# A change to a kernel

A Trainium2 kernel in raw Bass. Each change is traced through the code before it is run; then its result is given, and at the end why.

## The inputs

From the reference program:

~~~python
kernel_name = 'mk_conv_attn_hybrid_d2_conv_nchw128_r2_8d187c'
~~~

The reference program's inputs, by name, type and shape:

~~~text
x: float32 [4, 64, 32, 32]
L0_conv_gamma: float32 [64]
L0_conv_beta: float32 [64]
L0_conv_W_in: float32 [256, 64]
L0_conv_conv_w: float32 [128, 1, 4]
L0_conv_conv_b: float32 [128]
L0_conv_W_x: float32 [36, 128]
L0_conv_W_dt: float32 [128, 4]
L0_conv_b_dt: float32 [128]
L0_conv_A_log: float32 [128, 16]
L0_conv_D_skip: float32 [128]
L0_conv_W_out: float32 [64, 128]
L0_conv_W_p: float32 [64, 64]
L0_conv_b_p: float32 [64]
L0_conv_s1: float32 [1]
L0_conv_s2: float32 [1]
L1_attn_Wq: float32 [64, 64]
L1_attn_Wk: float32 [64, 64]
L1_attn_Wv: float32 [64, 64]
L1_ffn_ffn_w1: float32 [33, 19, 64, 256]
L1_ffn_ffn_b1: float32 [33, 19, 256]
L1_ffn_ffn_w2: float32 [33, 19, 256, 64]
L1_ffn_ffn_b2: float32 [33, 19, 64]
L1_ffn_wq: float32 [33, 19, 64, 64]
L1_ffn_wk: float32 [33, 19, 64, 64]
L1_ffn_wv: float32 [33, 19, 64, 64]
L1_ffn_wo: float32 [33, 19, 64, 64]
L1_ffn_attn_mask: bool [33, 19]
L1_ffn_ffn_mask: bool [33, 19]
~~~

## The kernel

This version passes the check below. Parts that the changes do not touch are left out, as marked.

~~~python
import concourse.bass as bass
from concourse import mybir
from contextlib import ExitStack
FP32 = mybir.dt.float32
BF16 = mybir.dt.bfloat16
I32 = mybir.dt.int32
U32 = mybir.dt.uint32
U8 = mybir.dt.uint8
ALU = mybir.AluOpType
ACT = mybir.ActivationFunctionType
AX = mybir.AxisListType
B, C, L = 4, 64, 1024
DI, NS, DR = 128, 16, 4
NSEQ = 2 * B
NSTEP, NOPS, HID = 33, 19, 256
XW = L + 4
HALF = 512
T2C = 2 * L
VW = 66
EPS = 1e-5
SCALE = float(C) ** -0.5
IDN, PAIR, CEN, MEAN, CAUS, SELV, IOTA = 0, 128, 256, 384, 512, 640, 672
CONSTW = IOTA + 72
MASKW = -(-NSTEP * NOPS // 4)
def atleast(eng, sem, value):
    if not isinstance(value, int) or value > 0:
        eng.wait_ge(sem, value)
def settle(eng, sem, value, passed):
    eng.wait_ge(sem, value)
    eng.sem_inc(passed, 1)
def build_prepare(nc, w, inp):
    ctx = ExitStack()
    with ctx:
        def sb(name, shape, dt=FP32):
            return ctx.enter_context(nc.sbuf_tensor(name, shape, dt))
        def sem(name):
            return ctx.enter_context(nc.semaphore(name))
# ... lines 38 to 41 left out
        NCA, NCB, NG, NBC, NDT, NO, NP, NQ, NK, NV, NX = range(11)
# ... lines 43 to 54 left out
        pw = [ctx.enter_context(nc.psum_tensor(f"pw{i}", [128, HALF], FP32)) for i in range(2)]
        pg = pw[0]
        pd = [ctx.enter_context(nc.psum_tensor(f"pd_{i}", [128, L], FP32)) for i in range(2)]
        pv = ctx.enter_context(nc.psum_tensor("pv", [128, L], FP32))
# ... lines 59 to 73 left out
        def _(sp):
            xd = inp["x"].rearrange("b c h w -> c b (h w)")
            sp.dma_start(xx[0:C, :].rearrange("c (b t) -> c b t", b=B), xd).then_inc(x_in, 16)
            xg = inp["x"].rearrange("b (g j) h w -> j g b (h w)", j=8)
            for j in range(8):
                sp.dma_start(xx[C + 8 * j:C + 8 * j + 8, :].rearrange("g (b t) -> g b t", b=B),
                             xg[j, :, :, :]).then_inc(x_in, 16)
            sp.dma_start(win[:, :, :], inp["W_in"].rearrange("(j d) c -> d j c", j=2)).then_inc(w_in, 16)
            sp.dma_start(conv_w[:, :], inp["conv_w"].rearrange("d a k -> d (a k)")).then_inc(w_in, 16)
            for half in range(2):
                sp.dma_start(w["gam"][C * half:C * half + C, :], inp["gamma"].rearrange("(c a) -> c a", a=1)).then_inc(w_in, 16)
                sp.dma_start(w["bet"][C * half:C * half + C, :], inp["beta"].rearrange("(c a) -> c a", a=1)).then_inc(w_in, 16)
            for r in range(2):
                sp.dma_start(w["xst"][C * r:C * r + C, :].rearrange("c (p t) -> c p t", p=2),
                             inp["x"].rearrange("(p r) c h w -> r c p (h w)", r=2)[r, :, :, :]).then_inc(xst_in, 16)
            sp.wait_ge(xst_in, 32)
        @block.gpsimd
        def _(pool):
            nc.gpsimd.memset(nat[:, :, :], 0.0).then_inc(zeroed, 1)
            nc.gpsimd.memset(w["eps"][:, :], EPS).then_inc(zeroed, 1)
            nc.gpsimd.memset(w["xs"][:, :], 0.0).then_inc(zeroed, 1)
            pool.wait_ge(zeroed, 1)
            for i, name in ((0, "s1"), (1, "s2")):
                pool.dma_start(w["scol"][:, i:i + 1], inp[name].rearrange("(a c) -> a c", a=1).broadcast_to((128, 1))).then_inc(pool_w_in, 16)
            pool.dma_start(mask_words[:, 0, :], inp["attn_mask"].rearrange("(a w) -> a w", a=1)).then_inc(pool_w_in, 16)
            pool.dma_start(mask_words[:, 1, :], inp["ffn_mask"].rearrange("(a w) -> a w", a=1)).then_inc(pool_w_in, 16)
            for r in range(2):
                s = slice(C * r, C * r + C)
                for slot, name in ((NP, "W_p"), (NQ, "Wq"), (NK, "Wk"), (NV, "Wv")):
                    pool.dma_start(nat[s, slot, s], inp[name]).then_inc(pool_w_in, 16)
                pool.dma_start(w["bp"][s, :], inp["b_p"].rearrange("(c a) -> c a", a=1)).then_inc(pool_w_in, 16)
            n = NSTEP * NOPS
            nc.gpsimd.memset(w["code"][:, n:], 1000.0).then_inc(code_chain, 1)
            pool.wait_ge(cst_in, 16)
            pool.wait_ge(pool_w_in, 16 * 14)
            nc.gpsimd.tensor_copy(flags[:, :, :], mask_bytes[:, :, 0:NSTEP * NOPS]).then_inc(code_chain, 1)
            pool.wait_ge(code_chain, 2)
            nc.gpsimd.tensor_scalar(flags[:, 1, :], flags[:, 1, :], 2.0, None, ALU.mult).then_inc(code_chain, 1)
            pool.wait_ge(code_chain, 3)
            nc.gpsimd.tensor_tensor(flags[:, 0, :], flags[:, 0, :], flags[:, 1, :], ALU.add).then_inc(code_chain, 1)
            pool.wait_ge(code_chain, 4)
            nc.gpsimd.tensor_scalar(flags[:, 1, :], flags[:, 0, :], 0.0, 1000.0, ALU.is_equal, ALU.mult).then_inc(code_chain, 1)
            pool.wait_ge(code_chain, 5)
            nc.gpsimd.tensor_tensor(flags[:, 0, :], flags[:, 0, :], flags[:, 1, :], ALU.add).then_inc(code_chain, 1)
            pool.wait_ge(code_chain, 6)
            nc.gpsimd.tensor_tensor(w["code"][:, 0:n].rearrange("a (b o) -> a b o", o=NOPS),
                                    flags[:, 0, :].rearrange("a (b o) -> a b o", o=NOPS),
                                    cst[0:1, IOTA:IOTA + NSTEP].unsqueeze(2).broadcast_to((1, NSTEP, NOPS)), ALU.add).then_inc(code_chain, 1)
        @block.scalar
        def _(act):
            act.dma_start(cst[:, :], inp["consts"]).then_inc(cst_in, 16)
            act.wait_ge(zeroed, 1)
            for j, row in ((0, 0), (2, 64), (3, 96), (1, 32)):
                act.dma_start(nat[row:row + 32, NBC, :], inp["W_x"][DR:DR + 32, :]).then_inc(act_w_in, 16)
            act.dma_start(nat[0:DR, NX, :], inp["W_x"][0:DR, :]).then_inc(act_w_in, 16)
            act.dma_start(nat[:, NDT, 0:DR], inp["W_dt"]).then_inc(act_w_in, 16)
            act.dma_start(nat[0:C, NO, :], inp["W_out"]).then_inc(act_w_in, 16)
            act.dma_start(a_log[:, :], inp["A_log"]).then_inc(act_w_in, 16)
            act.dma_start(w["cb"][:, :], inp["conv_b"].rearrange("(d a) -> d a", a=1)).then_inc(act_w_in, 16)
            act.dma_start(w["bdt"][:, :], inp["b_dt"].rearrange("(d a) -> d a", a=1)).then_inc(act_w_in, 16)
            act.dma_start(w["dsk"][:, :], inp["D_skip"].rearrange("(d a) -> d a", a=1)).then_inc(act_w_in, 16)
            act.wait_ge(gn_chain, 4)
            act.wait_ge(zeroed, 2)
            nc.scalar.activation(gdev[:, :], gdev[:, :], ACT.Ln, bias=w["eps"][:, :]).then_inc(gsd_done, 1)
            act.wait_ge(gsd_done, 1)
            nc.scalar.activation(grs[:, :], gdev[:, :], ACT.Exp, scale=-0.5).then_inc(grs_done, 1)
            def square(b):
                act.wait_ge(dev_done, b + 1)
                atleast(act, var_done, b - 1)
                nc.scalar.activation(sq[b % 2][:, :], pd[b % 2][:, :], ACT.Square).then_inc(sq_done, 1)
            def log(b):
                act.wait_ge(var_done, b + 1)
                nc.scalar.activation(sd[b][:, :], pv[:, :], ACT.Ln, bias=w["eps"][:, :]).then_inc(sd_done, 1)
            square(0)
            for b in range(B):
                if b + 1 < B:
                    square(b + 1)
                log(b)
            act.wait_ge(act_w_in, 16 * 11)
            nc.scalar.activation(a_log[:, :], a_log[:, :], ACT.Exp).then_inc(a_exp, 1)
            act.wait_ge(sd_done, B)
            nc.scalar.activation(sd[0][:, :], sd[0][:, :], ACT.Exp, scale=-0.5).then_inc(rs_done, 1)
            act.wait_ge(w_in, 16 * 6)
            act.wait_ge(zeroed, 3)
            for b in range(B):
                if b + 1 < B:
                    nc.scalar.activation(sd[b + 1][:, :], sd[b + 1][:, :], ACT.Exp, scale=-0.5).then_inc(rs_done, 1)
                act.wait_ge(zt_done, b + 1)
                plain, shuffled = b * XW, (B + b) * XW
                nc.scalar.activation(w["xs"][C:128, plain + 4:plain + 4 + L], zt[b][0:C, :], ACT.Identity,
                                     bias=w["bet"][0:C, :], scale=w["gam"][0:C, :])
                nc.scalar.activation(w["xs"][0:C, shuffled + 3:shuffled + 3 + L], zt[b][C:128, :], ACT.Identity,
                                     bias=w["bet"][C:128, :], scale=w["gam"][C:128, :]).then_inc(act_x, 1)
# ... lines 167 to 189 left out
            def group_normed(b):
                atleast(dve, dev_done, b - 1)
                nc.vector.tensor_scalar(z0[b % 2][:, :], xx[:, b * L:(b + 1) * L], gstat[:, 0, b:b + 1], grs[:, b:b + 1],
                                        ALU.subtract, ALU.mult).then_inc(z0_done, 1)
            def keep(b):
                dve.wait_ge(sq_done, b + 1)
                nc.vector.tensor_copy(zt[b][:, :], pd[b % 2][:, :]).then_inc(dev_out, 1)
# ... lines 197 to 200 left out
                if b + 2 < B:
                    group_normed(b + 2)
            dve.wait_ge(w_in, 16 * 6)
            dve.wait_ge(zeroed, 1)
            for slot, lo, hi in ((NCA, 3, 2), (NCB, 1, 0)):
                for part, tap in ((0, lo), (1, hi)):
                    nc.vector.tensor_scalar(nat[:, slot, C * part:C * part + C], win[:, 0, :],
                                            conv_w[:, tap:tap + 1], None, ALU.mult).then_inc(scaled, 1)
            nc.vector.tensor_copy(nat[:, NG, 0:C], win[:, 1, :]).then_inc(scaled, 1)
            def turned_out(n):
                slot, to, by = turns[n]
                dve.wait_ge(turned, n + 1)
                nc.vector.tensor_scalar(to[:, :], pw[n % 2][:, 0:128], by, None, ALU.mult).then_inc(weight_out, 1)
            dve.wait_ge(zeroed, 3)
            for b in range(B):
                turned_out(2 * b)
                turned_out(2 * b + 1)
                if turns[2 * b][1] is wpT:
                    dve.wait_ge(weight_out, 2 * b + 1)
                    nc.vector.tensor_scalar(wpg[:, :], wpT[:, :], w["gam"][:, :], None, ALU.mult).then_inc(wpg_done, 1)
                dve.wait_ge(rs_done, b + 1)
                dve.wait_ge(dev_out, b + 1)
                nc.vector.tensor_tensor(zt[b][:, :], zt[b][:, :], sd[b][:, :], ALU.mult).then_inc(zt_done, 1)
                dve.wait_ge(zt_done, b + 1)
                plain, shuffled = b * XW, (B + b) * XW
                nc.vector.tensor_scalar(w["xs"][0:C, plain + 3:plain + 3 + L], zt[b][0:C, :], w["gam"][0:C, :],
                                        w["bet"][0:C, :], ALU.mult, ALU.add).then_inc(dve_x, 1)
                nc.vector.tensor_scalar(w["xs"][C:128, shuffled + 4:shuffled + 4 + L], zt[b][C:128, :], w["gam"][C:128, :],
                                        w["bet"][C:128, :], ALU.mult, ALU.add).then_inc(dve_x, 1)
            turned_out(8)
            turned_out(9)
            dve.wait_ge(turned, len(turns) + 1)
            nc.vector.tensor_scalar(w["wdt"][:, :], pw[0][:, 0:128], 0.5, None, ALU.mult).then_inc(weight_out, 1)
            dve.wait_ge(wp_centred, 1)
            nc.vector.tensor_copy(w["wp"][:, :], pd[0][:, 0:128])
            nc.vector.tensor_tensor(w["bp"][:, :], w["bp"][:, :], pd[0][:, 128:129], ALU.add)
            dve.wait_ge(a_exp, 1)
            nc.vector.tensor_scalar(w["aneg"][:, :], a_log[:, :], -1.0, None, ALU.mult)
            nc.vector.tensor_scalar(w["hcb"][:, :], w["cb"][:, :], 0.5, None, ALU.mult)
        @block.tensor
        def _(pe):
            pe.wait_ge(cst_in, 16)
            pe.wait_ge(aggr_done, B)
            nc.tensor.matmul(pg[:, 0:2 * B], cst[:, PAIR:PAIR + 128], mv[:, :, :].rearrange("p b s -> p (b s)"),
                             start=True, stop=True).then_inc(pair_done, 1)
            def deviations(b):
                pe.wait_ge(z0_done, b + 1)
                atleast(pe, dev_out, b - 1)
                atleast(pe, sq_done, b - 1)
                for h in range(2):
                    last = nc.tensor.matmul(pd[b % 2][:, h * HALF:(h + 1) * HALF], cst[:, CEN:CEN + 128],
                                            z0[b % 2][:, h * HALF:(h + 1) * HALF], start=True, stop=True)
                last.then_inc(dev_done, 1)
            def variances(b):
                pe.wait_ge(sq_done, b + 1)
                atleast(pe, sd_done, b)
                for h in range(2):
                    last = nc.tensor.matmul(pv[:, h * HALF:(h + 1) * HALF], cst[:, MEAN:MEAN + 128],
                                            sq[b % 2][:, h * HALF:(h + 1) * HALF], start=True, stop=True)
                last.then_inc(var_done, 1)
            deviations(0)
            for b in range(B):
                if b + 1 < B:
                    deviations(b + 1)
                variances(b)
            pe.wait_ge(scaled, 5)
            pe.wait_ge(act_w_in, 16 * 11)
            pe.wait_ge(pool_w_in, 16 * 14)
            for n, (slot, _, _) in enumerate(turns):
                atleast(pe, weight_out, n - 1)
                nc.tensor.transpose(pw[n % 2][:, 0:128], nat[:, slot, :], cst[:, IDN:IDN + 128]).then_inc(turned, 1)
            pe.wait_ge(wpg_done, 1)
            nc.tensor.matmul(pd[0][:, 0:128], cst[:, CEN:CEN + 128], wpg[:, :], start=True, stop=True)
            nc.tensor.matmul(pd[0][:, 128:129], wpT[:, :], w["bet"][:, :], start=True, stop=True).then_inc(wp_centred, 1)
            pe.wait_ge(weight_out, len(turns))
            nc.tensor.matmul(pw[0][:, 0:128], nat[:, NX, :], wdtT[:, :], start=True, stop=True).then_inc(turned, 1)
def build_scan(nc, w, inp):
    ctx = ExitStack()
    with ctx:
        def sb(name, shape, dt=FP32):
            return ctx.enter_context(nc.sbuf_tensor(name, shape, dt))
        def ps(name, shape):
            return ctx.enter_context(nc.psum_tensor(name, shape, FP32))
        def sem(name):
            return ctx.enter_context(nc.semaphore(name))
        u2 = [sb(f"u2_{i}", [DI, L]) for i in range(2)]
        gate = [sb(f"gate_{i}", [DI, L]) for i in range(2)]
        dt = [sb(f"dt_{i}", [DI, L]) for i in range(2)]
        dtu = [sb(f"dtu_{i}", [DI, L]) for i in range(2)]
        bc3 = [sb(f"bc3_{i}", [128, L], BF16) for i in range(2)]
        yg = [sb(f"yg_{i}", [DI, L]) for i in range(2)]
        da = [sb(f"da_{i}", [DI, L]) for i in range(2)]
        cc = [sb(f"cc_{i}", [DI, L]) for i in range(2)]
        hh = [sb(f"hh_{i}", [DI, L]) for i in range(2)]
        hc = [sb(f"hc_{i}", [DI, L]) for i in range(2)]
        th, xb = sb("th", [DI, L]), sb("xb", [DI, L])
        th2, xb2 = sb("th2", [DI, L]), sb("xb2", [DI, L])
        ex, one = sb("ex", [DI, L]), sb("one", [DI, L])
        ln, rl = sb("ln", [DI, L]), sb("rl", [DI, L])
        rest, yt = sb("rest", [128, L]), sb("yt", [DI, L])
        pb = [ps(f"pb_{i}", [DI, L]) for i in range(2)]
        pc = ps("pc", [DI, HALF])
        px = ps("px", [128, HALF])
        py = ps("py", [DI, L])
        b_full, c_full, c_out = sem("b_full"), sem("c_full"), sem("c_out")
        dbu_done, da_done, scan_done = sem("dbu_done"), sem("da_done"), sem("scan_done")
        hc_done, hc_used, y_free, yg_done = sem("hc_done"), sem("hc_used"), sem("y_free"), sem("yg_done")
        px_full, px_free = sem("px_full"), sem("px_free")
        u_done, g_done, e_done, one_done, lost_done, part_done, l_done, dt_done, dtu_done = (
            sem("u_done"), sem("g_done"), sem("e_done"), sem("one_done"), sem("lost_done"), sem("part_done"),
            sem("l_done"), sem("dt_done"), sem("dtu_done"))
        bc1_done, bc_chain = sem("bc1_done"), sem("bc_chain")
        xm_done, stacked = sem("xm_done"), sem("stacked")
        res_scaled, res_added, ysum_done, act_passed = sem("res_scaled"), sem("res_added"), sem("ysum_done"), sem("act_passed")
        res2 = sb("res2", [128, HALF])
        BC_OPS = 3
        PIECES = 8
        ident, xs = w["cst"][:, IDN:IDN + 128], w["xs"]
        def half(h):
            return slice(h * HALF, (h + 1) * HALF)
        def use(q, piece, out_before):
            return PIECES * q + piece + 2 * out_before
        def kinds(q):
            return (0, 2, 3, 1) if isinstance(q, int) and q == 0 else (0, 1, 2, 3)
        def place(q, kind, h):
            return 2 * kinds(q).index(kind) + h
        def bank(q, piece):
            return pc if isinstance(q, int) and q == 0 and piece % 2 else px
        block = ctx.enter_context(nc.Block())
        pool_passed = sem("pool_passed")
        def pe_piece(pe, q, b, s, out_before, piece):
            kind, h, par = kinds(q)[piece // 2], piece % 2, s
            k = use(q, piece, out_before)
            early = isinstance(q, int) and q == 0
            px = bank(q, piece)
            atleast(pe, px_free, k - 1 if early and kinds(q)[(piece - 1) // 2] != 3 else k)
            at = (s * B + b) * XW + h * HALF
            if kind == 0:
                nc.tensor.matmul(px[:, :], w["wca"][:, :], xs[:, bass.ds(at + 3, HALF)], start=True, stop=False)
                last = nc.tensor.matmul(px[:, :], w["wcb"][:, :], xs[:, bass.ds(at + 1, HALF)], start=False, stop=True)
            elif kind == 1:
                last = nc.tensor.matmul(px[:, :], w["wg"][:, :], xs[:, bass.ds(at + 3, HALF)], start=True, stop=True)
            else:
                pe.wait_ge(u_done, 2 * q + h + 1)
                last = nc.tensor.matmul(px[:, :], (w["wdt"] if kind == 2 else w["wbc"])[:, :], u2[par][:, half(h)],
                                        start=True, stop=True)
            last.then_inc(px_full, 1)
        def pe_b(pe, u, n, par, q):
            if n == 0:
                pe.wait_ge(bc_chain, BC_OPS * (q + 1))
            atleast(pe, scan_done, u - 1)
            for h in range(2):
                last = nc.tensor.matmul(pb[n % 2][:, half(h)], w["sel"][:, n, :], bc3[par][:, half(h)], start=True, stop=True)
            last.then_inc(b_full, 1)
        def pe_c(pe, u, n, par, h):
            atleast(pe, c_out, 2 * u + h)
            if isinstance(u, int) and u == 0 and h == 0:
                pe.wait_ge(px_free, PIECES)
            nc.tensor.matmul(pc[:, :], w["sel"][:, NS + n, :], bc3[par][:, half(h)], start=True, stop=True).then_inc(c_full, 1)
        def pe_sum(pe, u, n, q, h):
            if h == 0:
                pe.wait_ge(hc_done, u + 1)
            if n == 0:
                atleast(pe, y_free, 2 * q - 1 + h)
            nc.tensor.matmul(py[:, half(h)], ident, hc[n % 2][:, half(h)], start=(n == 0), stop=(n == NS - 1)).then_inc(hc_used, 1)
        def pe_out(pe, b, h, k):
            atleast(pe, px_free, k)
            pe.wait_ge(ysum_done, b + 1)
            pe.wait_ge(res_added, 2 * b + 2)
            nc.tensor.matmul(px[:, :], w["wo"][:, :], yg[0][:, half(h)], start=True, stop=False)
            nc.tensor.matmul(px[:, :], ident, w["xm"][:, bass.ds(b * L + h * HALF, HALF)], start=False, stop=True).then_inc(px_full, 1)
        def pe_last_out(pe, b, k):
            pe.wait_ge(px_free, k)
            pe.wait_ge(c_out, 2 * NS * NSEQ)
            pe.wait_ge(res_added, 2 * b + 2)
            pe.wait_ge(yg_done, 2 * b + 1)
            for h, bank in ((0, px), (1, pc)):
                nc.tensor.matmul(bank[:, :], ident, w["xm"][:, b * L + h * HALF:b * L + (h + 1) * HALF], start=True, stop=False)
                nc.tensor.matmul(bank[:, :], w["wo"][:, :], yg[0][:, half(h)], start=False, stop=False)
            for h, bank in ((0, px), (1, pc)):
                pe.wait_ge(yg_done, 2 * b + 2 + h)
                nc.tensor.matmul(bank[:, :], w["wo"][:, :], yg[1][:, half(h)], start=False, stop=True).then_inc(px_full, 1)
        def pe_units(pe, b, s, first=False, nxt=None, out=None):
            q, par = 2 * b + s, s
            for n in range(NS):
                u = NS * q + n
                m = (n - 2) % NS
                late = not (first and n < 2)
                pe_c(pe, u, n, par, 0)
                if late:
                    pe_sum(pe, u - 2, m, q if n >= 2 else q - 1, 0)
                if n < NS - 1:
                    pe_b(pe, u + 1, n + 1, par, q)
                elif nxt:
                    pe_b(pe, u + 1, 0, nxt[1], q + 1)
                pe_c(pe, u, n, par, 1)
                if late:
                    pe_sum(pe, u - 2, m, q if n >= 2 else q - 1, 1)
                if nxt and 1 <= n <= PIECES:
                    pe_piece(pe, 2 * nxt[0] + nxt[1], *nxt, n - 1)
                if out and n in (9, 10):
                    pe_out(pe, out[0], n - 9, out[1] + n - 9)
        @block.tensor
        def _(pe):
            for piece in range(PIECES):
                pe_piece(pe, 0, 0, 0, 0, piece)
            pe_b(pe, 0, 0, 0, 0)
            pe_units(pe, 0, 0, first=True, nxt=(0, 1, 0))
            with pe.Fori(0, B - 1) as b:
                pe_units(pe, b, 1, nxt=(b + 1, 0, b))
                pe_units(pe, b + 1, 0, nxt=(b + 1, 1, b), out=(b, use(2 * b + 4, 0, b)))
            b = B - 1
            pe_units(pe, b, 1)
            u = NS * NSEQ
            for back in (2, 1):
                for h in range(2):
                    pe_sum(pe, u - back, NS - back, NSEQ - 1, h)
            pe_last_out(pe, b, use(NSEQ, 0, b))
        def act_piece(act, q, par, out_before, piece):
            kind, h = kinds(q)[piece // 2], piece % 2
            px = bank(q, piece)
            k = use(q, piece, out_before)
            act.wait_ge(px_full, k + 1)
            if kind == 0:
                atleast(act, u_done, 2 * q + h - 1)
                nc.scalar.activation(th[:, half(h)], px[:, :], ACT.Tanh, bias=w["hcb"][:, :], scale=0.5)
                nc.scalar.activation(xb[:, half(h)], px[:, :], ACT.Identity, bias=w["cb"][:, :]).then_inc(px_free, 1)
            elif kind == 1:
                atleast(act, g_done, 2 * q + h - 1)
                nc.scalar.activation(th2[:, half(h)], px[:, :], ACT.Tanh, scale=0.5)
                nc.scalar.activation(xb2[:, half(h)], px[:, :], ACT.Identity).then_inc(px_free, 1)
            elif kind == 2:
                atleast(act, dt_done, q)
                nc.scalar.activation(ex[:, half(h)], px[:, :], ACT.Abs, bias=w["bdt"][:, :])
                nc.scalar.activation(rl[:, half(h)], px[:, :], ACT.Relu, bias=w["bdt"][:, :]).then_inc(px_free, 1)
            else:
                nc.scalar.activation(bc3[par][:, half(h)], px[:, :], ACT.Copy).then_inc(bc1_done, 1)
        def act_one(act, q, out_before, h):
            act.wait_ge(px_free, use(q, place(q, 2, h), out_before) + 1)
            nc.scalar.activation(ex[:, half(h)], ex[:, half(h)], ACT.Exp, scale=-1.0).then_inc(e_done, 1)
            act.wait_ge(e_done, 2 * q + h + 1)
            nc.scalar.activation(one[:, half(h)], ex[:, half(h)], ACT.Identity, bias=1.0).then_inc(one_done, 1)
        def act_ln(act, q):
            act.wait_ge(one_done, 2 * q + 2)
            nc.scalar.activation(ln[:, :], one[:, :], ACT.Ln).then_inc(l_done, 1)
        def act_exp(act, u, n, par, q):
            if n == 0:
                act.wait_ge(dt_done, q + 1)
            atleast(act, scan_done, u - 1)
            nc.scalar.activation(da[n % 2][:, :], dt[par][:, :], ACT.Exp, scale=w["aneg"][:, n:n + 1]).then_inc(da_done, 1)
        def act_c(act, u, n, h):
            act.wait_ge(c_full, 2 * u + h + 1)
            if h == 0:
                atleast(act, hc_done, u - 1)
            nc.scalar.activation(cc[n % 2][:, half(h)], pc[:, :], ACT.Copy).then_inc(c_out, 1)
        def act_out(act, b, h, k, bank=px):
            if isinstance(k, int):
                act.wait_ge(px_full, k + 1)
            else:
                settle(act, px_full, k + 1, act_passed)
            nc.scalar.activation(w["xm"][0:C, bass.ds(b * L + h * HALF, HALF)], bank[0:C, :], ACT.Copy).then_inc(px_free, 1)
        def act_residual(act, b, h):
            if h:
                settle(act, res_added, 2 * b + h, act_passed)
            for i, to in ((0, w["xm"][:, bass.ds(b * L + h * HALF, HALF)]), (1, res2[:, :])):
                last = nc.scalar.activation(to, xs[:, bass.ds((i * B + b) * XW + 3 + h * HALF, HALF)], ACT.Copy,
                                            scale=w["scol"][:, i:i + 1])
            last.then_inc(res_scaled, 1)
        def act_units(act, b, s, nxt=None, out=None):
            q, par = 2 * b + s, s
            for n in range(NS):
                u = NS * q + n
                act_c(act, u, n, 0)
                if nxt and 2 <= n <= PIECES + 1:
                    act_piece(act, 2 * nxt[0] + nxt[1], nxt[1], nxt[2], n - 2)
                if out and n in (10, 11):
                    act_out(act, out[0], n - 10, out[1] + n - 10)
                if s == 1 and n in (12, 14):
                    act_residual(act, b, (n - 12) // 2)
                act_c(act, u, n, 1)
                if n < NS - 1:
                    act_exp(act, u + 1, n + 1, par, q)
                elif nxt:
                    act_exp(act, u + 1, 0, nxt[1], q + 1)
                if nxt and n in (6, 7):
                    act_one(act, 2 * nxt[0] + nxt[1], nxt[2], n - 6)
                if nxt and n == 10:
                    act_ln(act, 2 * nxt[0] + nxt[1])
        @block.scalar
        def _(act):
            for piece in range(PIECES):
                if piece == 6:
                    act_ln(act, 0)
                act_piece(act, 0, 0, 0, piece)
                if piece in (2, 3):
                    act_one(act, 0, 0, piece - 2)
            act_exp(act, 0, 0, 0, 0)
            act_units(act, 0, 0, nxt=(0, 1, 0))
            with act.Fori(0, B - 1) as b:
                act_units(act, b, 1, nxt=(b + 1, 0, b))
                act_units(act, b + 1, 0, nxt=(b + 1, 1, b), out=(b, use(2 * b + 4, 0, b)))
            b = B - 1
            act_units(act, b, 1)
            for h in range(2):
                act_out(act, b, h, use(NSEQ, 0, b) + h, (px, pc)[h])
            act.drain().then_inc(xm_done, 1)
        def dve_piece(dve, q, par, out_before, piece):
            kind, h = kinds(q)[piece // 2], piece % 2
            px = bank(q, piece)
            k = use(q, piece, out_before)
            if kind == 0:
                dve.wait_ge(px_free, k + 1)
                atleast(dve, yg_done, q - 1)
                nc.vector.scalar_tensor_tensor(u2[par][:, half(h)], th[:, half(h)], 1.0, xb[:, half(h)],
                                               ALU.add, ALU.mult).then_inc(u_done, 1)
            elif kind == 1:
                dve.wait_ge(px_free, k + 1)
                atleast(dve, yg_done, q - 1)
                nc.vector.scalar_tensor_tensor(gate[par][:, half(h)], th2[:, half(h)], 1.0, xb2[:, half(h)],
                                               ALU.add, ALU.mult).then_inc(g_done, 1)
            elif kind == 3:
                dve.wait_ge(bc1_done, 2 * q + h + 1)
                if h == 0:
                    atleast(dve, bc_chain, BC_OPS * q)
                nc.vector.tensor_tensor(rest[64:128, half(h)], px[64:128, :], bc3[par][64:128, half(h)],
                                        ALU.subtract).then_inc(px_free, 1)
        def dve_lost(dve, q):
            dve.wait_ge(one_done, 2 * q + 2)
            nc.vector.scalar_tensor_tensor(ex[:, :], one[:, :], 1.0, ex[:, :], ALU.subtract, ALU.subtract).then_inc(lost_done, 1)
        def dve_parts(dve, q, par, out_before):
            dve.wait_ge(px_free, use(q, place(q, 3, 1), out_before) + 1)
            base = BC_OPS * q
            nc.vector.tensor_copy(bc3[par][64:128, :], rest[64:128, :]).then_inc(bc_chain, 1)
            dve.wait_ge(bc_chain, base + 1)
            nc.vector.tensor_tensor(rest[96:128, :], rest[96:128, :], bc3[par][96:128, :], ALU.subtract).then_inc(bc_chain, 1)
            dve.wait_ge(bc_chain, base + 2)
            nc.vector.tensor_copy(bc3[par][96:128, :], rest[96:128, :]).then_inc(bc_chain, 1)
        def dve_dt(dve, q, par):
            dve.wait_ge(l_done, q + 1)
            dve.wait_ge(part_done, q + 1)
            atleast(dve, da_done, NS * (q - 1))
            nc.vector.tensor_tensor(dt[par][:, :], ln[:, :], rl[:, :], ALU.add).then_inc(dt_done, 1)
        def dve_dtu(dve, q, par):
            dve.wait_ge(dt_done, q + 1)
            atleast(dve, dbu_done, NS * (q - 1))
            nc.vector.tensor_tensor(dtu[par][:, :], dt[par][:, :], u2[par][:, :], ALU.mult).then_inc(dtu_done, 1)
        def dve_unit(dve, u, n, par, q):
            dve.wait_ge(b_full, u + 1)
            if n == 0:
                dve.wait_ge(dtu_done, q + 1)
            nc.vector.tensor_tensor(pb[n % 2][:, :], pb[n % 2][:, :], dtu[par][:, :], ALU.mult).then_inc(dbu_done, 1)
            dve.wait_ge(da_done, u + 1)
            dve.wait_ge(dbu_done, u + 1)
            atleast(dve, hc_done, u - 1)
            nc.vector.tensor_tensor_scan(hh[n % 2][:, :], da[n % 2][:, :], pb[n % 2][:, :], 0.0,
                                         ALU.mult, ALU.add).then_inc(scan_done, 1)
        def dve_y(dve, q, s, h):
            dve.wait_ge(hc_used, 2 * NS * (q + 1) - 1 + h)
            if h == 0:
                atleast(dve, yg_done, q)
            nc.vector.scalar_tensor_tensor(yt[:, half(h)], u2[s][:, half(h)], w["dsk"][:, :], py[:, half(h)],
                                           ALU.mult, ALU.add).then_inc(y_free, 1)
        def dve_units(dve, b, s, nxt=None, prev=None):
            q, par = 2 * b + s, s
            for n in range(NS):
                u = NS * q + n
                if prev and n == 2:
                    for h in range(2):
                        dve_y(dve, q - 1, prev[1], h)
                dve_unit(dve, u, n, par, q)
                if nxt:
                    qn = 2 * nxt[0] + nxt[1]
                    if 3 <= n <= 6:
                        dve_piece(dve, qn, nxt[1], nxt[2], n - 3)
                    if n in (8, 9):
                        dve_piece(dve, qn, nxt[1], nxt[2], n - 2)
                    if n == 8:
                        dve_lost(dve, qn)
                    if n == 10:
                        dve_parts(dve, qn, nxt[1], nxt[2])
                    if n == 12:
                        dve_dt(dve, qn, nxt[1])
                    if n == 13:
                        dve_dtu(dve, qn, nxt[1])
        @block.vector
        def _(dve):
            for piece in range(PIECES - 2):
                dve_piece(dve, 0, 0, 0, piece)
                if piece == 3:
                    dve_lost(dve, 0)
            dve_parts(dve, 0, 0, 0)
            dve_dt(dve, 0, 0)
            dve_dtu(dve, 0, 0)
            for piece in (PIECES - 2, PIECES - 1):
                dve_piece(dve, 0, 0, 0, piece)
            dve_units(dve, 0, 0, nxt=(0, 1, 0))
            with dve.Fori(0, B - 1) as b:
                dve_units(dve, b, 1, nxt=(b + 1, 0, b), prev=(b, 0))
                dve_units(dve, b + 1, 0, nxt=(b + 1, 1, b), prev=(b, 1))
            b = B - 1
            dve_units(dve, b, 1, prev=(b, 0))
            for h in range(2):
                dve_y(dve, NSEQ - 1, 1, h)
                dve.wait_ge(y_free, 2 * NSEQ - 1 + h)
                nc.vector.tensor_tensor(yg[1][:, half(h)], yt[:, half(h)], gate[1][:, half(h)], ALU.mult).then_inc(yg_done, 1)
        def pool_hc(pool, u, n):
            pool.wait_ge(scan_done, u + 1)
            pool.wait_ge(c_out, 2 * u + 2)
            atleast(pool, hc_used, 2 * (u - 1))
            nc.gpsimd.tensor_tensor(hc[n % 2][:, :], hh[n % 2][:, :], cc[n % 2][:, :], ALU.mult).then_inc(hc_done, 1)
        def pool_dt(pool, q):
            settle(pool, lost_done, q + 1, pool_passed)
            nc.gpsimd.tensor_tensor(rl[:, :], rl[:, :], ex[:, :], ALU.subtract).then_inc(part_done, 1)
        def pool_gate(pool, q, s, b):
            pool.wait_ge(y_free, 2 * q + 2)
            atleast(pool, px_free, use(2 * b + 2, 0, b - 1) + 2 if not isinstance(b, int) or b > 0 else 0)
            nc.gpsimd.tensor_tensor(yg[s][:, :], yt[:, :], gate[s][:, :], ALU.mult).then_inc(yg_done, 1)
        def pool_ysum(pool, q):
            pool.wait_ge(yg_done, q + 1)
            nc.gpsimd.tensor_tensor(yg[0][:, :], yg[0][:, :], yg[1][:, :], ALU.add).then_inc(ysum_done, 1)
        def pool_residual(pool, b, h):
            settle(pool, res_scaled, 2 * b + h + 1, pool_passed)
            at = w["xm"][:, bass.ds(b * L + h * HALF, HALF)]
            nc.gpsimd.tensor_tensor(at, at, res2[:, :], ALU.add).then_inc(res_added, 1)
        def pool_units(pool, b, s, nxt=None, prev=None):
            q = 2 * b + s
            for n in range(NS):
                pool_hc(pool, NS * q + n, n)
                if prev and n == 2:
                    pool_gate(pool, q - 1, prev[1], prev[0])
                if prev and n == 5 and prev[1] == 1:
                    pool_ysum(pool, q - 1)
                if nxt and n == 8:
                    pool_dt(pool, 2 * nxt[0] + nxt[1])
                if s == 1 and n in (12, 14):
                    pool_residual(pool, b, (n - 12) // 2)
        @block.gpsimd
        def _(pool):
            pool_dt(pool, 0)
            pool_units(pool, 0, 0, nxt=(0, 1, 0))
            with pool.Fori(0, B - 1) as b:
                pool_units(pool, b, 1, nxt=(b + 1, 0, b), prev=(b, 0))
                pool_units(pool, b + 1, 0, nxt=(b + 1, 1, b), prev=(b, 1))
            pool_units(pool, B - 1, 1, prev=(B - 1, 0))
        @block.sync
        def _(sp):
            xm = w["xm"][0:C, :].rearrange("c (p r t) -> c r p t", p=2, r=2)
            xm2 = w["xm2"][:, :].rearrange("c (p t) -> c p t", p=2)
            sp.wait_ge(px_free, use(2 * B, 0, B - 2) + 2)
            sp.dma_start(xm2[0:C, :, :], xm[:, 0, :, :]).then_inc(stacked, 16)
            sp.dma_start(xm2[C:128, 0, :], xm[:, 1, 0, :]).then_inc(stacked, 16)
            sp.wait_ge(xm_done, 1)
            sp.dma_start(xm2[C:128, 1, :], xm[:, 1, 1, :]).then_inc(stacked, 16)
            sp.wait_ge(stacked, 48)
class Attention:
    GRP = T2C // 128
    def __init__(self, nc, ctx, w, causal):
        tag = "l1_" if causal else "ex_"
        def sb(name, shape):
            return ctx.enter_context(nc.sbuf_tensor(tag + name, shape, FP32))
        def ps(name, shape):
            return ctx.enter_context(nc.psum_tensor(tag + name, shape, FP32))
        self.nc, self.w, self.causal = nc, w, causal
        self.qt, self.kt = sb("qt", [128, T2C]), sb("kt", [128, T2C])
        self.vv = sb("vv", [128, self.GRP, 2, VW])
        self.qs = [sb(f"qs_{r}", [128, 128]) for r in range(2)]
        self.p = [sb(f"p_{r}", [128, L]) for r in range(2)]
        self.pts = [sb(f"pts_{r}", [128, L]) for r in range(2)]
        self.o2 = sb("o2", [128, 2, C])
        self.mx, self.nm, self.rc = sb("mx", [128, 2]), sb("nm", [128, 2]), sb("rc", [128, 2])
        self.s = [ps(f"s_{r}", [128, L]) for r in range(2)]
        self.pt = [ps(f"pt_{j}", [128, HALF]) for j in range(2)]
        self.ob = [ps(f"ob_{r}", [128, HALF]) for r in range(2)]
        names = ("at_zero", "qk_full", "q_out", "k_out", "v_full", "v_out0", "v_out1", "qs_ready", "s_full", "mx_done",
                 "nm_done", "p_done", "tr0", "tr1", "pt0_out", "pt1_out", "o_full", "rc_done", "o_out", "ot_full", "ot_out")
        self.passed = ctx.enter_context(nc.semaphore(tag + "passed"))
        (self.at_zero, self.qk_full, self.q_out, self.k_out, self.v_full, self.v_out0, self.v_out1, self.qs_ready,
         self.s_full, self.mx_done, self.nm_done, self.p_done, self.tr0, self.tr1, self.pt0_out, self.pt1_out,
         self.o_full, self.rc_done, self.o_out, self.ot_full, self.ot_out) = (
            ctx.enter_context(nc.semaphore(tag + name)) for name in names)
    def before(self, eng, sem, k, g, value):
        if not (isinstance(g, int) and g == 0 and (self.causal is False or value <= 0)):
            atleast(eng, sem, value)
    def blocks(self, i):
        return i + 1 if self.causal else L // 128
    def seconds(self, k, g, i, r):
        if not self.causal:
            return 2 * self.GRP * k + 2 * g + r
        return (g - i) + 2 * (i - 4) + r
# ... lines 690 to 719 left out
    def values(self, m):
        return self.vv[:, 4 * m:4 * m + 4, :, :].rearrange("p g r c -> p (g r) c")[:, :, 0:C]
# ... lines 722 to 745 left out
    def pe_turn(self, pe, k, g, i, r):
        nc, t, n = self.nc, 2 * (self.GRP * k + g) + r, self.blocks(i)
        pe.wait_ge(self.p_done, t + 1)
        if isinstance(k, int) and isinstance(g, int) and k == 0 and g == 0 and r == 0:
            pe.wait_ge(self.k_out, 4)
        for j in range(min(n, 4)):
# ... lines 752 to 780 left out
    def pe_group(self, pe, k, g, i, p, prev):
        for r in range(2):
            self.pe_scores(pe, k, g, i, p, r)
            if prev:
                self.pe_values(pe, k, prev[0], prev[1], prev[2], r)
            if r == 0 and prev:
                self.pe_turn(pe, k, prev[0], prev[1], 1)
            if r == 1:
# ... lines 789 to 819 left out
    def dve_group(self, dve, k, g, i, prev, finish):
        for r in range(2):
            self.dve_max(dve, k, g, i, r)
            if prev:
                self.dve_output(dve, k, prev[0], r)
            if r == 0 and prev:
                self.dve_turned(dve, k, prev[0], prev[1], 1)
            if r == 1:
# ... lines 828 to 859 left out
    def pool_group(self, pool, k, g):
        nc = self.nc
        for r in range(2):
            t = 2 * (self.GRP * k + g) + r
            self.before(pool, self.s_full, k, g, t - 1)
            if not (isinstance(t, int) and t == 0):
                settle(pool, self.qs_ready, t, self.passed)
            rows = slice(C * r, C * r + C)
# ... lines 868 to 893 left out
    def act_all(self, act, k):
        self.each(act, lambda g, i, p, prev: self.act_group(act, k, g, i, prev), lambda g, i, p: self.act_turned(act, k, g, i, 1))
    def dve_all(self, dve, k, finish):
        self.each(dve, lambda g, i, p, prev: self.dve_group(dve, k, g, i, prev, finish),
                  lambda g, i, p: self.dve_tail(dve, k, g, i, finish))
# ... lines 899 to 903 left out
def build_attend(nc, w, inp):
    ctx = ExitStack()
    with ctx:
        def sb(name, shape):
            return ctx.enter_context(nc.sbuf_tensor(name, shape, FP32))
        def sem(name):
            return ctx.enter_context(nc.semaphore(name))
# ... lines 911 to 915 left out
        NCH = T2C // HALF
        def col(c):
            return slice(c * HALF, (c + 1) * HALF)
        dev_at = [at.s[0][:, 0:HALF], at.s[0][:, HALF:L], at.ob[0][:, :], at.ob[1][:, :]]
        var_at = [at.s[1][:, 0:HALF], at.s[1][:, HALF:L], at.pt[0][:, :], at.pt[1][:, :]]
        def pe_norm(pe, call, src, ready, after=None):
# ... lines 922 to 948 left out
        def _(pool):
            at.prepare_pool(pool)
            pool.wait_ge(at.at_zero, 3)
            at.pool_all(pool, 0)
        @block.tensor
        def _(pe):
            def project():
                for c in range(NCH):
                    nc.tensor.matmul(dev_at[c], w["wp"][:, :], w["xm2"][:, col(c)], start=True, stop=True).then_inc(wp_full, 1)
            pe_norm(pe, 0, w["xm2"], lambda eng, c: None, project)
            pe_norm(pe, 1, t1, lambda eng, c: eng.wait_ge(t1_done, c + 1))
            at.pe_project(pe, 0, zq, lambda eng, c: eng.wait_ge(ln_z, NCH + c + 1), w["wq1"], w["wk1"], w["wv1"])
            at.pe_all(pe, 0)
            pe_norm(pe, 2, w["t2"], lambda eng, c: eng.wait_ge(at.ot_out, at.GRP))
        @block.scalar
        def _(act):
            act_norm(act, 0)
            act_norm(act, 1)
            at.act_project(act, 0)
            at.act_all(act, 0)
            act_norm(act, 2)
        @block.vector
        def _(dve):
            for c in range(NCH):
                dve.wait_ge(ln_rs, c + 1)
                dve.wait_ge(wp_full, c + 1)
                nc.vector.tensor_tensor(za[:, col(c)], dev_at[c], sd[:, col(c)], ALU.mult).then_inc(ln_z, 1)
                dve.wait_ge(ln_z, c + 1)
                nc.vector.scalar_tensor_tensor(t1[:, col(c)], za[:, col(c)], w["bp"][:, :], w["xst"][:, col(c)],
                                               ALU.add, ALU.add).then_inc(t1_done, 1)
            dve_norm(dve, 1, zq)
            at.dve_project(dve, 0)
            def finish(eng, k, g):
                eng.wait_ge(at.ot_full, g + 1)
                nc.vector.tensor_tensor(w["t2"][:, bass.ds(g * 128, 128)], at.ob[1][:, 256:384], t1[:, bass.ds(g * 128, 128)],
                                        ALU.add).then_inc(at.ot_out, 1)
            at.dve_all(dve, 0, finish)
            dve_norm(dve, 2, w["h"])
def build_experts(nc, w, inp, out):
    ctx = ExitStack()
    with ctx:
        def sb(name, shape, dt=FP32):
            return ctx.enter_context(nc.sbuf_tensor(name, shape, dt))
        def sem(name):
            return ctx.enter_context(nc.semaphore(name))
# ... lines 994 to 1008 left out
        NCH, GRP = T2C // HALF, Attention.GRP
        ATT_LOADS, HID_LOADS, FFN_LOADS = 8 * 16, 3 * 16, 4 * 16
        RUNS = (4, 3, 3)
        PICK = 9
        def col(c):
            return slice(c * HALF, (c + 1) * HALF)
# ... lines 1015 to 1051 left out
        def _(sp):
            def attend(k, kf, e):
                settle(sp, h_att, NCH * k, passed)
                for i, name in enumerate(("wq", "wk", "wv", "wo")):
                    src = inp[name].rearrange("b o i j -> i (b o) j")[:, bass.ds(e, 1), :].rearrange("i a j -> i (a j)")
                    for r in range(2):
                        s = slice(C * r, C * r + C)
                        sp.dma_start(wa[i][s, s], src).then_inc(att_loaded, 16)
            def feed(k, ka, e, j, b):
                settle(sp, h_ffn, NCH * k, passed)
                s1 = inp["ffn_w1"].rearrange("b o i j -> i (b o) j")[:, bass.ds(e, 1), :].rearrange("i a j -> i (a j)")
                for r in range(2):
                    sp.dma_start(w1[r][C * r:C * r + C, :], s1).then_inc(hid_loaded, 16)
                sb1 = inp["ffn_b1"].rearrange("b o (m i) -> i m (b o)", m=2)[:, :, bass.ds(e, 1)]
                sp.dma_start(b1[:, :].unsqueeze(2), sb1, allow_slow_non_contiguous=True).then_inc(hid_loaded, 16)
                s2 = inp["ffn_w2"].rearrange("b o (m i) j -> i (b o) m j", m=2)[:, bass.ds(e, 1), :, :].rearrange("i a m j -> i (a m) j")
                for r in range(2):
                    sp.dma_start(w2[r][:, :, C * r:C * r + C], s2).then_inc(ffn_loaded, 16)
                sb2 = inp["ffn_b2"].rearrange("b o i -> i (b o)")[:, bass.ds(e, 1)]
                for r in range(2):
                    sp.dma_start(b2[C * r:C * r + C, :], sb2).then_inc(ffn_loaded, 16)
            sp.wait_ge(zeroed, 8)
            run(sp, attend, feed)
            dst = out.rearrange("(p r) c h w -> r c p (h w)", r=2)
            for p in range(2):
                sp.wait_ge(added, 2 * p + 2)
                for r in range(2):
                    sp.dma_start(dst[r, :, p, :], yy[C * r:C * r + C, p * L:(p + 1) * L]).then_inc(stored, 16)
            sp.wait_ge(stored, 4 * 16)
        @block.gpsimd
        def _(pool):
            for t in wa:
                nc.gpsimd.memset(t[:, :], 0.0).then_inc(zeroed, 1)
            for t in w1:
                nc.gpsimd.memset(t[:, :], 0.0).then_inc(zeroed, 1)
            for t in w2:
                nc.gpsimd.memset(t[:, :, :], 0.0).then_inc(zeroed, 1)
            at.prepare_pool(pool)
            pool.wait_ge(at.at_zero, 3)
            run(pool, lambda k, kf, e: at.pool_all(pool, k), lambda k, ka, e, j, b: None)
        @block.tensor
        def _(pe):
            def attend(k, kf, e):
                pe.wait_ge(att_loaded, ATT_LOADS * k + ATT_LOADS)
                pe.wait_ge(h_ffn, NCH * kf)
                at.pe_project(pe, k, h, lambda eng, c: None, wa[0], wa[1], wa[2])
                at.pe_all(pe, k)
                for c in range(NCH):
                    pe.wait_ge(at.ot_out, GRP * k + 4 * c + 4)
                    if c >= 2:
                        pe.wait_ge(h_att, NCH * k + c - 1)
                    nc.tensor.matmul(at.pt[c % 2][:, :], wa[3][:, :], yy[:, col(c)], start=True, stop=True).then_inc(wo_full, 1)
            def hidden(k, c):
                for r in range(2):
                    for m, used in ((0, zh_act), (1, zh_dve)):
                        if c:
                            pe.wait_ge(used, 2 * (NCH * k + c - 1) + r + 1)
                        nc.tensor.matmul(at.s[r][:, col(m)], w1[r][:, 128 * m:128 * m + 128], h[:, col(c)],
                                         start=True, stop=True).then_inc(z1_full, 1)
            def feed(k, ka, e, j, b):
                pe.wait_ge(hid_loaded, HID_LOADS * k + HID_LOADS)
                pe.wait_ge(h_ffn, NCH * k)
                pe.wait_ge(h_att, NCH * ka)
                hidden(k, 0)
                for c in range(NCH):
                    if c + 1 < NCH:
                        hidden(k, c + 1)
                    if c == 0:
                        pe.wait_ge(ffn_loaded, FFN_LOADS * k + FFN_LOADS)
                    pe.wait_ge(zh_act, 2 * (NCH * k + c) + 2)
                    pe.wait_ge(zh_dve, 2 * (NCH * k + c) + 2)
                    if c >= 2:
                        pe.wait_ge(h_ffn, NCH * k + c - 1)
                    for n, (r, m) in enumerate(((0, 0), (0, 1), (1, 0), (1, 1))):
                        last = nc.tensor.matmul(at.pt[c % 2][:, :], w2[r][:, m, :], zh[r][m][:, :],
                                                start=(n == 0), stop=(n == 3))
                    last.then_inc(z2_full, 1)
                    if c == 1:
                        pe.wait_ge(h_ffn, NCH * k + 1)
                        turn_row()
            def turn_row():
                nc.tensor.transpose(at.ob[0][:, 0:128], h[:, 0:128], w["cst"][:, IDN:IDN + 128]).then_inc(row_full, 1)
            def select(j, ka, b):
                pe.wait_ge(h_att, NCH * ka)
                turn_row()
            turn_row()
            run(pe, attend, feed, select)
        @block.scalar
        def _(act):
            def attend(k, kf, e):
                at.act_project(act, k)
                at.act_all(act, k)
            def feed(k, ka, e, j, b):
                for c in range(NCH):
                    for r in range(2):
                        act.wait_ge(z1_full, 4 * (NCH * k + c) + 2 * r + 1)
                        if r == 0:
                            act.wait_ge(z2_full, NCH * k + c)
                        nc.scalar.activation(zh[r][0][:, :], at.s[r][:, col(0)], ACT.Relu, bias=b1[:, 0:1]).then_inc(zh_act, 1)
            run(act, attend, feed)
        @block.vector
        def _(dve):
            def finish(eng, k, g):
                n = GRP * k + g
                eng.wait_ge(at.ot_full, n + 1)
                nc.vector.tensor_scalar(yy[:, bass.ds(g * 128, 128)], at.ob[1][:, 256:384], 1.0, None, ALU.mult).then_inc(at.ot_out, 1)
            def attend(k, kf, e):
                at.dve_project(dve, k)
                at.dve_all(dve, k, finish)
                for c in range(NCH):
                    dve.wait_ge(wo_full, NCH * k + c + 1)
                    nc.vector.tensor_copy(h[:, col(c)], at.pt[c % 2][:, :]).then_inc(h_att, 1)
            def feed(k, ka, e, j, b):
                for c in range(NCH):
                    for r in range(2):
                        dve.wait_ge(z1_full, 4 * (NCH * k + c) + 2 * r + 2)
                        if r == 0:
                            dve.wait_ge(z2_full, NCH * k + c)
                        nc.vector.tensor_scalar(zh[r][1][:, :], at.s[r][:, col(1)], b1[:, 1:2], 0.0, ALU.add, ALU.max).then_inc(zh_dve, 1)
                    if c == 2:
                        write_word(j, b)
                    dve.wait_ge(z2_full, NCH * k + c + 1)
                    nc.vector.tensor_scalar(h[:, col(c)], at.pt[c % 2][:, :], b2[:, :], None, ALU.add).then_inc(h_ffn, 1)
                    if c == 1:
                        argmax(j)
            def argmax(j):
                base = PICK * j
                dve.wait_ge(row_full, j + 1)
                nc.vector.tensor_copy(row[:, 0:NOPS], at.ob[0][0:1, 0:NOPS]).then_inc(pick, 1)
                settle(dve, pick, base + 1, passed)
                nc.vector.max(top[:, :], row[:, 0:NOPS]).then_inc(pick, 1)
                settle(dve, pick, base + 2, passed)
                nc.vector.max_index(idx[:, :], top[:, :], row[:, 0:NOPS]).then_inc(pick, 1)
            def write_word(j, b):
                base = PICK * j
                settle(dve, pick, base + 3, passed)
                op = dve.value_load(idx[0:1, 0:1], min_val=0, max_val=NOPS - 1)
                at_step = (b + 1) * NOPS + op
                nc.vector.tensor_reduce(nxt[:, :], w["code"][0:1, bass.DynSlice(at_step, NSTEP, NOPS)], AX.X, ALU.min).then_inc(pick, 1)
                dve.wait_ge(pick, base + 4)
                nc.vector.tensor_copy(nxt_i[:, :], nxt[:, :]).then_inc(pick, 1)
                dve.wait_ge(pick, base + 5)
                atleast(dve, word_read, 5 * j)
                nc.vector.tensor_scalar(word[:, 0:1], nxt_i[:, :], 2, None, ALU.arith_shift_right).then_inc(pick, 1)
                nc.vector.tensor_scalar(word[:, 1:2], nxt_i[:, :], 1, None, ALU.bitwise_and).then_inc(pick, 1)
                nc.vector.tensor_scalar(word[:, 2:3], nxt_i[:, :], 1, 1, ALU.arith_shift_right, ALU.bitwise_and).then_inc(pick, 1)
                nc.vector.tensor_copy(word[:, 3:4], idx[:, 0:1]).then_inc(pick, 1)
                dve.wait_ge(pick, base + PICK)
                dve.sem_inc(word_done, 1)
            def select(j, ka, b):
                argmax(j)
                write_word(j, b)
            def end(ka, kf):
                settle(dve, h_att, NCH * ka, passed)
                settle(dve, h_ffn, NCH * kf, passed)
                for c in range(NCH):
                    nc.vector.tensor_tensor(yy[:, col(c)], w["t2"][:, col(c)], h[:, col(c)], ALU.add).then_inc(added, 1)
            select(0, 0, -1)
            run(dve, attend, feed, select, end)
INPUTS = {"x": "x", "gamma": "L0_conv_gamma", "beta": "L0_conv_beta", "W_in": "L0_conv_W_in",
# ... lines 1212 to 1218 left out
def program(nc, inp, out):
    ctx = ExitStack()
    with ctx:
# ... lines 1222 to 1227 left out
        w = {name: ctx.enter_context(nc.sbuf_tensor("w_" + name, shape, FP32)) for name, shape in shapes.items()}
        with ExitStack() as scans:
            for name, shape in scan_only.items():
                w[name] = scans.enter_context(nc.sbuf_tensor("w_" + name, shape, FP32))
            w["sel"] = scans.enter_context(nc.sbuf_tensor("w_sel", [128, 32, 128], BF16))
            build_prepare(nc, w, inp)
            with nc.sbuf_tensor("w_xm", [128, B * L], FP32) as w["xm"]:
                build_scan(nc, w, inp)
        w["t2"] = ctx.enter_context(nc.sbuf_tensor("w_t2", [128, T2C], FP32))
        w["h"] = ctx.enter_context(nc.sbuf_tensor("w_h", [128, T2C], FP32))
# ... lines 1238 to 1254 left out
def kernel(**inputs):
# ... lines 1256 to 1266 left out
    for name, a in arrays.items():
        inp[name[3:]] = nc.dram_tensor(name, a.shape, mybir.dt.from_np(a.dtype), kind="ExternalInput").ap()
    out = nc.dram_tensor("out", (B, C, 32, 32), FP32, kind="ExternalOutput").ap()
# ... lines 1270 to 1273 left out
~~~

## The check

Each version is built for the chip and then run in the instruction-level simulator with its race detector on. The run must end, and the outputs must be finite and agree with the reference within bounds. A version can fail by a data race, a semaphore race, a deadlock, NaN or inf, wrong values, a read of memory that it has not written, or a refusal by the build. The simulator fills memory that was never written with NaN and refuses most reads of bytes that still belong to an earlier tile. The race detector takes semaphore waits and drains, with what follows from them, as order. Queue order serves between TensorE's matmuls and transposes, except in the row-tile case below; on another engine it does not order a compute instruction's write after an earlier compute instruction's read, whatever the distance. It also counts as data races, when nothing orders them, two engines on one PSUM bank and 32-partition quadrant, reads included; two matmuls from different row tiles of one tiling mode into one bank and quadrant; and two Pool instructions in which different Q7 cores both read or both write the same 16 partitions, the cores being counted from each operand's start partition. A wait on an engine's compute instruction covers its earlier compute instructions. Most reads of SBUF or PSUM bytes last written under another tensor's name are refused, padding included.

## Change 1, to the kernel above

~~~diff
--- before.py
+++ after.py
@@ -398,8 +398,8 @@
                     pe_sum(pe, u - 2, m, q if n >= 2 else q - 1, 1)
                 if nxt and 1 <= n <= PIECES:
                     pe_piece(pe, 2 * nxt[0] + nxt[1], *nxt, n - 1)
-                if out and n in (9, 10):
-                    pe_out(pe, out[0], n - 9, out[1] + n - 9)
+                if out and n in (10, 11):
+                    pe_out(pe, out[0], n - 10, out[1] + n - 10)
         @block.tensor
         def _(pe):
             for piece in range(PIECES):
@@ -473,8 +473,8 @@
                 act_c(act, u, n, 0)
                 if nxt and 2 <= n <= PIECES + 1:
                     act_piece(act, 2 * nxt[0] + nxt[1], nxt[1], nxt[2], n - 2)
-                if out and n in (10, 11):
-                    act_out(act, out[0], n - 10, out[1] + n - 10)
+                if out and n in (11, 12):
+                    act_out(act, out[0], n - 11, out[1] + n - 11)
                 if s == 1 and n in (12, 14):
                     act_residual(act, b, (n - 12) // 2)
                 act_c(act, u, n, 1)
~~~

### Trace

1. Hunk 1 moves PE `pe_out` from n = 9, 10 to n = 10, 11. It touches px, `yg[0]`, `w["xm"]`, and waits on px_free, ysum_done and res_added; it increments px_full. Hunk 2 moves ACT `act_out` from n = 10, 11 to n = 11, 12. It reads px, writes `xm[0:C]`, waits px_full, and increments px_free and act_passed.

2. Do the half and use indices stay right? PE calls `pe_out(pe, out[0], n - 10, out[1] + n - 10)`, giving h = 0, 1 and k, k+1. ACT uses `n - 11`, giving the same pairs. With `use(2 * b + 4, 0, b)`, b = 0 gives k = 32, b = 1 gives 50, b = 2 gives 68. Pieces of q = 2b+3 use `8*q + piece + 2*b`: for b = 0 they are 24 to 31, for b = 2 they are 60 to 67. The outputs follow directly, and the next iteration's pieces start at use(2b+4, 0, b+1) = k+2. The numbering is intact.

3. Are px_free and px_full still incremented in numbered order? For b = 0, PE pieces run at n = 1..8, ACT pieces at n = 2..9, DVE pieces 6, 7 at n = 8, 9. `pe_out` h0 at n = 10 waits px_free >= 32. The last of those is DVE's subtract at n = 9, which waited `bc1_done`, so ACT's read of px is covered too. `pe_out` h1 at n = 11 waits 33, which only `act_out` h0 supplies. One use of px is open at a time, so neither a bank conflict nor an ambiguous increment appears.

4. Can PE n = 11 and ACT n = 11 wait on each other? PE at n = 11 issues `pe_c` h0, and `pe_c` h1 waits c_out >= 2u+1, met by `act_c(u, 11, 0)`. ACT's next instruction is `act_out` h0, waiting px_full >= 33, incremented by PE at n = 10. It frees px, and PE's `pe_out` h1 proceeds. ACT then takes `act_c` h1, whose c_full came from PE before `pe_out` h1. At n = 12 ACT waits c_full from PE's `pe_c(12, 0)`, after `pe_out` h1 in PE order; that needs c_out 2u, given by ACT at n = 11. `act_out` h1 waits px_full >= 34, already issued. No cycle.

5. Can PE n = 10 stall on DVE or Pool work that needs PE n = 10? DVE n = 9 needs b_full issued at PE n = 8, da_done from ACT at n = 8, and bc1_done from ACT n = 9, which needs c_full of PE n = 9. Pool's `pool_ysum` at n = 5 needs only units up to 5 and the gate at n = 2, whose y_free comes from DVE n = 2 and hc_used from PE n = 1. All precede PE n = 10.

6. Does `yg[0]` stay intact until the later reads? The next writer is `pool_gate` for q = 2(b+1), at n = 2 of the following units. It waits `use(2 * b + 2, 0, b - 1) + 2` with its b one higher: for first outputs 32 + 2 = 34, the ACT increment at n = 12. ACT waited px_full 34, which covers both output matmul pairs. `pool_ysum` follows the gates on ysum's own chain. Closed.

7. Does xm order hold? `pe_out` waits `res_added, 2 * b + 2`, so Pool has finished both halves. `act_out` h overwrites `xm[0:C]` only in half h, after px_full for that half's matmuls. Later residuals write other columns.

8. res2 is the subtler one: `act_residual(b, 0)` has no res_added wait. Its cover is `act_out` of b-1, whose px_full follows PE's wait res_added >= 2b. With b = 1, `act_out` now runs at n = 12 of units (1, 0), and the residual runs at n = 12 of units (1, 1), where `s == 1`. A full unit set lies between them, so the chain survives. The two calls never share a set.

9. Did something need the earlier px_free increments? The next pieces at n = 1 of the following set wait px_free >= k+2; ACT gives it at n = 12, with no dependence on that PE piece. DVE's `dve_parts` at n = 10 waits exactly k, supplied by DVE itself. `act_ln` at n = 10 depends on one_done from ACT n = 6, 7. Closed at those waits.

10. The tail: after b = 2, px_free totals 64 + 6 = 70. `pe_last_out` waits use(8, 0, 3) = 70 and SP waits use(8, 0, 2) + 2 = 70. Both counts match, since all six outputs still occur.

11. Weighing: no operand changes, only position by one unit on both engines. The riskiest access is the later `pe_out` h1 read of `yg[0]`, closed by `pool_gate`'s px_free wait; res2 is closed by the px_full chain of step 8. Left-out lines touch none of this. The forecast is a pass.

Verdict before the run: it passes the check (chance of passing: 96 in 100).

### Result

The version passed the check.

## Why change 1 passed

A near version deadlocked:

~~~text
DeadlockException: Deadlock detected!
simulate(): machine quiescent with 6 timeline(s) still parked — deadlock:
  Core 0: PE waits for ACT, ACT waits for PE.
  The program has branches, so an instruction said to be still to come may never run.
  Core 0: PE is stuck at I-1209 (EventSemaphore, just before kernel.py:370): px_free (Sem142) is 32 and must be >= 33. ACT I-1733 (Activation, kernel.py:427) adds 1 on each pass of its loop, and ACT is stuck in that loop at I-2336; 19 more instructions would add to it.
[cut]
~~~

From that version to this one:

~~~diff
--- before.py
+++ after.py
@@ -399,6 +399,6 @@
                 if nxt and 1 <= n <= PIECES:
                     pe_piece(pe, 2 * nxt[0] + nxt[1], *nxt, n - 1)
-                if out and n in (9, 10):
-                    pe_out(pe, out[0], n - 9, out[1] + n - 9)
+                if out and n in (10, 11):
+                    pe_out(pe, out[0], n - 10, out[1] + n - 10)
         @block.tensor
         def _(pe):
~~~

The fragile point is the crossed order of the PE and ACT queues around the single bank px. `pe_out` for h = 1 waits on px_free at k + 1, which only `act_out` for h = 0 supplies, and ACT reaches that call after `act_c(act, u, n, 0)` of the same unit.

In this version ACT drains half 0 at n = 11, and PE issues half 1 at n = 11 only after both `pe_c` calls of that unit. `act_c` therefore gets its c_full, `act_out` runs, and px_free rises from 32 to 33 in the first loop pass. The line that keeps this right is `if out and n in (10, 11):` in `pe_units`.

The near version kept PE at `n in (9, 10)` while ACT was already at (11, 12). PE then waited at n = 10 for px_free 33. ACT could not reach `act_out` because, at n = 11, `act_c` first waits on a c_full that PE issues after that blocked wait. The message shows "px_free (Sem142) is 32 and must be >= 33". It cuts off before naming ACT's wait at I-2336, which is likely this c_full wait.

The rule comes from the code's queue order and the message: a wait must not precede, on its own queue, the instruction its supplier needs.

On a chip. No chip run of this version is shown, and a pass in the simulator leaves that open.

The trace in hindsight. The forecast was right. Step 4 decided it: it walked PE and ACT through n = 11 and n = 12 and placed `pe_c` before the `pe_out` wait, which is the order that the near version breaks. Recounted, k is 32, 50 and 68, and the tail total is 70, as the trace says. Step 11 named the `yg[0]` read as the riskiest access, while the near run shows the tighter place is the px handoff that step 4 closed. The pass agrees with the closures in steps 5 to 9. No step rested on left-out lines.

To carry over. When a producer or consumer of a one-buffer handoff moves between unrolled units, check on both queues that the wait for the freed buffer comes after every instruction that the freeing engine needs before it can free.
